# A change to a kernel

A Trainium2 kernel in raw Bass. Each change is traced through the code before it is run; then its result is given, and at the end why.

## The inputs

From the reference program:

~~~python
kernel_name = 'mk_cond_resid_d2_seqx_r4_60f772'
~~~

The reference program's inputs, by name, type and shape:

~~~text
x: float32 [4, 512, 512]
cond_2048: float32 [4, 512]
L0_cond_W_emb: float32 [512, 1024]
L0_cond_b_emb: float32 [1024]
L0_cond_g_norm: float32 [512]
L0_cond_W_qkv: float32 [512, 1536]
L0_cond_g_q: float32 [32]
L0_cond_g_k: float32 [32]
L0_cond_W_out: float32 [512, 512]
L1_cond_W_ih: float32 [512, 1536]
L1_cond_W_hh: float32 [512, 1536]
L1_cond_b_ih: float32 [1536]
L1_cond_b_hh: float32 [1536]
~~~

## The kernel

This version passes the check below. Parts that the changes do not touch are left out, as marked.

~~~python
from contextlib import ExitStack
import concourse.bass as bass
from concourse import mybir
ALU = mybir.AluOpType
ACT = mybir.ActivationFunctionType
F32 = mybir.dt.float32
F32R = mybir.dt.float32r
AX_X = mybir.AxisListType.X
P = 128
B, T, D = 4, 512, 512
HEADS = 16
DH = D // HEADS
KT = D // P
TT = T // P
G = HEADS // 4
EPS = 1e-6
BLK = P // B
QD = 32
N_TILES = G * TT
# ... lines 20 to 26 stand in the diff
        def sb(name, shape):
            return ctx.enter_context(nc.sbuf_tensor(name, shape, F32))
        def sem(name):
            return ctx.enter_context(nc.semaphore(name))
        wqkv = sb("wqkv", [P, KT, 3 * D])
# ... lines 32 to 38 stand in the diff
        condT = sb("condT", [P, KT, B])
        bembT = sb("bembT", [P, 2 * KT])
# ... lines 41 to 48 stand in the diff
        xr = sb("xr", [P, TT, D])
        xnT = sb("xnT", [P, KT, T])
        xT = sb("xT", [P, KT, T])
        ssq = sb("ssq", [P, TT])
        ms = sb("ms", [P, TT])
        half_neg = sb("half_neg", [P, 8])
        rstd = sb("rstd", [P, TT])
        sq = sb("sq", [P, 2, 2 * P])
        embT = sq[:, 0, :]
        qk_ss = sb("qk_ss", [P, 2, 8])
        qk_ms = sb("qk_ms", [P, 2, 8])
        qk_rs = sb("qk_rs", [P, 2, 8])
# ... lines 61 to 69 stand in the diff
        rexp = sb("rexp", [P, P])
        rT_sb = sb("rT_sb", [P, 2, T])
# ... lines 72 to 105 stand in the diff
            "ssq_done", "rstd_done", "modb_ready", "xr_ready", "xn_ps", "xnT_dve", "xnT_act", "x_ps",
            "xT_ready", "out_sent", "pool_waited",
# ... lines 108 to 119 stand in the diff
            nat = lambda w: w.rearrange("(k p) n -> p k n", p=P)
            sp.dma_start(xb[:], x[0].rearrange("(t p) f -> p t f", p=P)).then_inc(ld_x, 16)
            sp.dma_start(wemb, nat(W_emb)).then_inc(ld_emb, 16)
            sp.wait_ge(ld_emb, 16)
# ... lines 124 to 140 stand in the diff
                pool.wait_ge(semaphore, value)
                pool.sem_inc(s["pool_waited"], 1)
            nc.gpsimd.memset(ident[:], 0.0).then_inc(s["ident_zero"], 1)
            pool.wait_ge(s["ident_zero"], 1)
            nc.gpsimd.affine_select(out=ident[:], in_=ident[:], compare_op=ALU.not_equal, fill=1.0, base=0,
                                    pattern=[[-1, P]], channel_multiplier=1).then_inc(s["ident_ready"], 1)
            nc.gpsimd.memset(half_neg[:], -0.5).then_inc(s["half_ready"], 1)
            def rms_of_rows(batch):
                await_on_pool(s["ssq_done"], (batch + 1))
                nc.gpsimd.tensor_scalar(ms[:], ssq[:], D * EPS, None, ALU.add).then_inc(s["ms_done"], 1)
                await_on_pool(s["ms_done"], (batch + 1))
                nc.gpsimd.tensor_tensor(rstd[:], ms[:], half_neg[:, 0:TT], ALU.pow).then_inc(s["rstd_done"], 1)
            await_on_pool(s["half_ready"], 1)
# ... lines 154 to 162 stand in the diff
                    n1 = (b * N_TILES + (n + 1))
                    await_on_pool(s["ss_done"], n1)
                    nc.gpsimd.tensor_scalar(qk_ms[:, n % 2], qk_ss[:, n % 2], DH * EPS, None, ALU.add).then_inc(s["qkms_done"], 1)
                    await_on_pool(s["qkms_done"], n1)
                    nc.gpsimd.tensor_tensor(qk_rs[:, n % 2], qk_ms[:, n % 2], half_neg[:], ALU.pow).then_inc(s["qkrs_done"], 1)
                    await_on_pool(s["qkrs_done"], n1)
# ... lines 169 to 197 stand in the diff
                return nc.tensor.transpose(dst, src, ident[:])
            pe.wait_ge(ld_cond, 16 * (KT + 2))
            pe.wait_ge(ld_emb, 16)
            pe.wait_ge(s["pm_zero"], 1)
            for k in range(KT):
                for j in range(4):
                    last = nc.tensor.matmul(ps[QD * j:QD * j + B, PM, 0:2 * P], condT[:, k, :],
                                            wemb[:, k, :].rearrange("p (c j x) -> p c j x", c=2 * KT, j=4)[:, :, j, :],
                                            start=(k == 0), stop=(k == KT - 1), tile_position=(0, QD * j))
            last.then_inc(s["emb_done"], 1)
# ... lines 208 to 210 left out
            for b in range(B):
                for c in range(KT):
                    pe.wait_ge(s["x1_ready"], (b * KT + (c + 1)))
                    for t in range(TT):
                        if c == 0:
                            pe.wait_ge(s["xr_ready"], (b * TT + (t + 1)))
                        last = transpose(ps[:, SC[c], P * t:P * t + P], xr[:, t, P * c:P * c + P])
                    last.then_inc(s["xn_ps"], 1)
                for c in range(KT):
                    for t in range(TT):
                        last = transpose(ps[:, X_BANKS[c], P * t:P * t + P], xb[:, t, P * c:P * c + P])
                    last.then_inc(s["x_ps"], 1)
                pe.wait_ge(ld_wqkv, 16)
                def transpose_stack(qk, i, bank):
                    for hh in range(4):
                        last = nc.tensor.transpose(ps[:, bank, P * hh:P * hh + P].bitcast(F32R),
                                                   split[:, qk, hh].rearrange("p c d -> p (c d)"), ident_r[:])
                    last.then_inc(s[("tq_done", "tk_done")[qk]], 1)
                for slot in range(N_SLOTS):
# ... lines 230 to 263 left out
                    if 0 <= m - 1 < N_QUADS:
# ... lines 265 to 269 left out
                        for kc in range(TT):
                            for hh in range(4):
                                last = nc.tensor.matmul(
# ... lines 273 to 291 left out
                    for hh in range(4):
                        if 0 <= m < N_QUADS:
                            pe.wait_ge(s["exp_done"], (b * (4 * N_QUADS) + (4 * m + hh + 1)))
                            for kc in range(TT):
                                last = transpose(ps[:, SC[hh], P * kc:P * kc + P], probs[:, hh, P * kc:P * kc + P])
                            last.then_inc(s["pt_done"], 1)
# ... lines 298 to 310 left out
                pe.wait_ge(ld_wout, 16)
                pe.wait_ge(s["oT_ready"], (b * G + (G + 1)))
                for c in range(KT):
                    for k in range(KT):
                        last = nc.tensor.matmul(ps[:, SC[c], :], wout[:, k, P * c:P * c + P], oT[:, k, :],
                                                start=(k == 0), stop=(k == KT - 1))
# ... lines 317 to 388 stand in the diff
                act.dma_start(condT[:, k, :], cond[:, P * k:P * k + P].rearrange("b p -> p b"),
                             allow_slow_non_contiguous=True).then_inc(ld_cond, 16)
            act.dma_start(bembT[:], b_emb.rearrange("(k p) -> p k", p=P), allow_slow_non_contiguous=True).then_inc(ld_cond, 16)
            act.dma_start(gnT[:], g_norm.rearrange("(k p) -> p k", p=P), allow_slow_non_contiguous=True).then_inc(ld_cond, 16)
            for hh in range(4):
                act.dma_start(g_row[:, 0, hh, :], g_q.partition_broadcast(P)).then_inc(ld_g, 16)
                act.dma_start(g_row[:, 1, hh, :], g_k.partition_broadcast(P)).then_inc(ld_g, 16)
            def sum_squares():
                for t in range(TT):
                    last = nc.scalar.activation(xr[:, t, :], xb[:, t, :], ACT.Square, accum_out=ssq[:, t:t + 1])
                last.then_inc(s["ssq_done"], 1)
            act.wait_ge(ld_x, 16)
            sum_squares()
            act.wait_ge(ld_g, 128)
            nc.scalar.mul(g_row[:, 1], g_row[:, 1], DH ** 0.5).then_inc(s["gk_ready"], 1)
            for b in range(B):
                act.wait_ge(s["modb_ready"], (b + 1))
                for c in (1, 3):
                    act.wait_ge(s["xn_ps"], (b * KT + (c + 1)))
                    nc.scalar.activation(xnT[:, c, :], ps[:, SC[c], :], ACT.Identity, bias=mod_b[:, KT + c:KT + c + 1],
                                         scale=mod_b[:, c:c + 1]).then_inc(s["xnT_act"], 1)
# ... lines 410 to 414 left out
                for slot in range(N_SLOTS):
# ... lines 416 to 423 left out
                    def evacuate_stack(qk, i, bank):
                        g, t = divmod(i, TT)
                        act.wait_ge(s[("tq_done", "tk_done")[qk]], (b * N_TILES + (i + 1)))
                        nc.scalar.activation(stacks[:, g % 2, qk, :, P * t:P * t + P],
                                             ps[:, bank, :].rearrange("p (h t) -> p h t", h=4),
                                             ACT.Copy).then_inc(s[("qT_ready", "kT_ready")[qk]], 1)
# ... lines 430 to 434 left out
                    if 0 <= m - 1 < N_QUADS:
                        g, q = divmod(m - 1, TT)
                        act.wait_ge(s["rtr_done"], (b * N_QUADS + m))
                        nc.scalar.activation(rT_sb[:, g % 2, P * q:P * q + P], ps[:, PJ[slot % 2], 3 * P:4 * P],
                                             ACT.Copy).then_inc(s["r_ready"], 1)
                    if 0 <= m < N_QUADS:
                        for hh in range(4):
                            if hh == 2 and i < N_TILES:
                                evacuate_stack(1, i, PM)
                            act.wait_ge(s["max_done"], (b * (4 * N_QUADS) + (4 * m + hh + 1)))
                            nc.scalar.activation(probs[:, hh, :], ps[:, SC[hh], :], ACT.Exp,
                                                 bias=negmax[:, m % 2, hh:hh + 1],
                                                 accum_out=sums[:, m % 2, hh:hh + 1]).then_inc(s["exp_done"], 1)
                        for hh in (2, 3):
# ... lines 449 to 488 stand in the diff
                dve.wait_ge(s["rstd_done"], (batch + 1))
                for t in range(TT):
                    nc.vector.tensor_scalar(xr[:, t, :], xb[:, t, :], rstd[:, t:t + 1], None, ALU.mult).then_inc(s["xr_ready"], 1)
            nc.vector.memset(ps[:, PM, :], 0.0).then_inc(s["pm_zero"], 1)
            dve.wait_ge(s["ident_ready"], 1)
            nc.vector.tensor_copy(ident_r[:], ident[:]).then_inc(s["identr_ready"], 1)
            dve.wait_ge(ld_cond, 16 * (KT + 2))
            nc.vector.tensor_scalar_add(bembT[:, 0:KT], bembT[:, 0:KT], 1.0).then_inc(s["bemb1"], 1)
            nc.vector.tensor_scalar_mul(gnT[:], gnT[:], D ** 0.5).then_inc(s["gn_ready"], 1)
            over_rms(0)
# ... lines 499 to 503 left out
            for c in range(KT):
                nc.vector.tensor_scalar(mod_all[:, :, c], embT[:, QD * c:QD * c + B], bembT[:, c:c + 1], gnT[:, c:c + 1],
                                        ALU.add, ALU.mult)
                last = nc.vector.tensor_scalar(mod_all[:, :, KT + c], embT[:, QD * (KT + c):QD * (KT + c) + B],
# ... lines 508 to 510 left out
            for b in range(B):
# ... lines 512 to 534 left out
                for slot in range(N_SLOTS):
# ... lines 536 to 542 left out
                    if 0 <= m < N_QUADS:
                        for hh in range(4):
                            dve.wait_ge(s["s_done"], (b * (4 * N_QUADS) + (4 * m + hh + 1)))
                            nc.vector.reduce_max(negmax[:, m % 2, hh:hh + 1], ps[:, SC[hh], :], AX_X,
                                                 negate=True).then_inc(s["max_done"], 1)
                        for hh in (0, 1):
                            dve.wait_ge(s["pt_done"], (b * (4 * N_QUADS) + (4 * m + hh + 1)))
                            nc.vector.tensor_copy(probsT[:, hh, :, :].rearrange("p k q -> p (k q)"),
                                                  ps[:, SC[hh], :]).then_inc(s["ptev_dve"], 1)
                        dve.wait_ge(s["exp_done"], (b * (4 * N_QUADS) + (4 * m + 4)))
# ... lines 553 to 555 left out
                    if 0 <= m < N_QUADS:
                        dve.wait_ge(s["recip_done"], (b * N_QUADS + (m + 1)))
                        if m > 0:
                            dve.wait_ge(s["rtr_done"], (b * N_QUADS + m))
                        nc.vector.tensor_copy(rexp[:].rearrange("p (h d) -> p h d", d=DH),
                                              recip[:].unsqueeze(2).broadcast_to([P, 4, DH])).then_inc(s["rexp_done"], 1)
                    if 0 <= m - 1 < N_QUADS and (m - 1) % TT == TT - 1:
# ... lines 563 to 629 stand in the diff
    import numpy as _np
    import concourse.bacc as _bacc
    from concourse import mybir as _mybir
# ... lines 633 to 635 left out
    for name in _INS:
        a = _np.ascontiguousarray(inputs[name])
        arrays[f"in_{name}"] = a
        args.append(nc.dram_tensor(f"in_{name}", a.shape, _mybir.dt.from_np(a.dtype), kind="ExternalInput").ap())
    args.append(nc.dram_tensor("out_0", (B, T, D), F32, kind="ExternalOutput").ap())
# ... lines 641 to 643 left out
~~~

## The check

Each version is built for the chip and then run in the instruction-level simulator with its race detector on. The run must end, and the outputs must be finite and agree with the reference within bounds. A version can fail by a data race, a semaphore race, a deadlock, NaN or inf, wrong values, a read of memory that it has not written, or a refusal by the build. The simulator fills memory that was never written with NaN and refuses most reads of bytes that still belong to an earlier tile.

## Change 1, to the kernel above

~~~diff
--- before.py
+++ after.py
@@ -20,7 +20,13 @@
 N_QUADS = G * TT
 LAG = 6
 N_SLOTS = N_QUADS + LAG + 1
-OUT_STEP = BLK - 1
+N_BLK = T // BLK
+RING = 36
+HIST = 16
+ENTRY = 3 * 17
+GCOL = 3 * P
+CAND = 3 * P // 2
+ADD = 8
 def attention_gru_kernel(nc, x, cond, W_emb, b_emb, g_norm, W_qkv, g_q, g_k, W_out,
                          W_ih, W_hh, b_ih, b_hh, out):
     with ExitStack() as ctx:
@@ -32,7 +38,6 @@
         whh = wqkv
         wout = sb("wout", [P, KT, D])
         wih = sb("wih", [P, KT, 3 * D])
-        stacks = ctx.enter_context(nc.sbuf_tensor("stacks", [P, 2, 2, 4, T], F32R))
         ident = sb("ident", [P, P])
         ident_r = ctx.enter_context(nc.sbuf_tensor("ident_r", [P, P], F32R))
         g_row = sb("g_row", [P, 2, 4, DH])
@@ -41,8 +46,8 @@
         gnT = sb("gnT", [P, KT])
         mod_all = sb("mod_all", [P, B, 2 * KT])
         mod_b = sb("mod_b", [P, 2 * KT])
-        brz = sb("brz", [P, 2 * D])
-        binT = sb("binT", [P, KT])
+        b_in = sb("b_in", [P, GCOL])
+        b_hid = sb("b_hid", [P, GCOL])
         x1T = sb("x1T", [P, KT, B, T])
         wemb = x1T[:].rearrange("p k b t -> p (k b t)")[:, 0:KT * 2 * D].rearrange("p (k n) -> p k n", k=KT)
         xb = sb("xb", [P, TT, D])
@@ -61,9 +66,6 @@
         qn = sb("qn", [P, 2, 2 * P])
         norm_qk = sb("norm_qk", [P, 2, 2 * P])
         split = ctx.enter_context(nc.sbuf_tensor("split", [P, 2, 4, 4, DH], F32R))
-        v_sb = sb("v_sb", [P, G, TT, P])
-        probs = sb("probs", [P, 4, T])
-        probsT = sb("probsT", [P, 4, TT, P])
         negmax = sb("negmax", [P, 2, 4])
         sums = sb("sums", [P, 2, 4])
         recip = sb("recip", [P, 4])
@@ -72,34 +74,32 @@
         oT = sb("oT", [P, G, T])
         xr_flat = xr[:].rearrange("p a b -> p (a b)")
         xb_flat = xb[:].rearrange("p a b -> p (a b)")
-        gi = xr_flat[:, 0:3 * D]
-        brz2 = gi[:, 0:2 * D]
-        x1_blk = xb_flat[:, 0:D].rearrange("p (c r) -> p c r", c=KT)
-        out_blk = xb_flat[:, D:2 * D].rearrange("p (u r) -> p u r", r=BLK)
-        out_full = xb_flat[:, 2 * D:3 * D]
-        out_rows = xr_flat[:, 3 * D:4 * D]
-        gi_nT = xb_flat[:, 3 * D:4 * D].rearrange("p (t u) -> p t u", t=BLK)
-        state = sb("state", [P, 2, KT * B])
-        qT = sb("qT", [P, P])
+        gi_main = xr_flat[:, 0:B * GCOL].rearrange("p (b n) -> p b n", b=B)
+        gi_cand = oT[:].rearrange("p g t -> p (g t)")[:, 0:B * CAND].rearrange("p (b n) -> p b n", b=B)
+        out_rows = xb_flat[:, 0:D]
+        hist = xb_flat[:, D:D + HIST * ENTRY].rearrange("p (t e s) -> p t e s", e=17, s=3)
+        hist_flat = xb_flat[:, D:D + HIST * ENTRY]
         gate_cols = lambda ap, g, j: ap.rearrange("p (g c j x) -> p g c j x", c=KT, j=4, x=QD)[:, g, :, j, :]
-        t_r = sb("t_r", [P, 16])
-        t_z = sb("t_z", [P, 16])
-        n_new = sb("n_new", [P, 16])
-        w_n = sb("w_n", [P, 16])
-        n_plus_h = sb("n_plus_h", [P, 16])
-        h_minus_n = sb("h_minus_n", [P, 16])
-        z_part = sb("z_part", [P, 16])
-        wait_mark = sb("wait_mark", [P, 1])
+        rT = sb("rT", [P, P])
+        znT = sb("znT", [P, 2, P])
+        r_pair = sb("r_pair", [P, 16, 2])
+        v_pair = sb("v_pair", [P, 16, 2])
+        t_z = sb("t_z", [P, 2, 8])
+        half_pos = sb("half_pos", [P, 1])
+        z_trip = sb("z_trip", [P, 16, 3])
+        with ExitStack() as attention_only:
+            stacks = attention_only.enter_context(nc.sbuf_tensor("stacks", [P, 2, 2, 4, T], F32R))
+            probs = attention_only.enter_context(nc.sbuf_tensor("probs", [P, 4, T], F32))
+            probsT = attention_only.enter_context(nc.sbuf_tensor("probsT", [P, 4, TT, P], F32))
+            v_sb = attention_only.enter_context(nc.sbuf_tensor("v_sb", [P, G, TT, P], F32))
+        seeds = sb("seeds", [P, RING, GCOL])
         ps = ctx.enter_context(nc.psum_tensor("ps", [P, 8, 512], F32))
         SC, PO, PJ, PM = (0, 1, 2, 3), 4, (5, 6), 7
         pj = lambda n: SC[n] if n < 4 else PJ[n % 2]
         X_BANKS = (PO, PJ[0], PJ[1], PM)
-        RQ, Z, RV, ZT, GR, GZ, GN, PH = range(8)
-        rT_ps = ps[:, RV, 0:P]
-        v_ps = ps[:, RV, P:P + 16]
-        zT_ps = ps[:, ZT, 0:P]
-        (ld_cond, ld_emb, ld_wqkv, ld_wout, ld_wih, ld_whh, ld_bias, ld_bias2, ld_x, ld_g, st_out) = (
-            sem(n) for n in ("ld_cond", "ld_emb", "ld_wqkv", "ld_wout", "ld_wih", "ld_whh", "ld_bias", "ld_bias2",
+        GI_BANKS, ROW_BANK = (6, 7), 6
+        (ld_cond, ld_emb, ld_wqkv, ld_wout, ld_wih, ld_whh, ld_bias, ld_gi, ld_x, ld_g, st_out) = (
+            sem(n) for n in ("ld_cond", "ld_emb", "ld_wqkv", "ld_wout", "ld_wih", "ld_whh", "ld_bias", "ld_gi",
                              "ld_x", "ld_g", "st_out"))
         s = {n: sem(n) for n in (
             "ident_zero", "ident_ready", "identr_ready", "emb_done", "bemb1", "gn_ready", "pm_zero", "embT_done", "mod_ready", "gk_ready",
@@ -108,12 +108,27 @@
             "proj_done", "sq_done", "ss_done", "recip_done", "half_ready", "norm_done", "high_done", "split_ready", "ms_done", "qkms_done", "qkrs_done", "qn_done", "tq_done", "tk_done", "qT_ready", "kT_ready",
             "s_done", "max_done", "exp_done", "pt_done", "ptev_dve", "ptev_act",
             "rexp_done", "rtr_done", "r_ready", "pv_done", "oT_ready", "ox_ready", "y_done", "x1_ready",
-            "brz_ready",  "x1blk_ready", "gi_done", "gi_ready", "gin_ready", "inject_done",
-            "outblk_done", "outT_done", "outrow_ready", "outfull_ready",
-            "rq_done", "z_done", "rT_done", "qT_done", "zT_done",  "w_done", "v_done",
-            "sd_done", "zp_done", "h_ready", "tr_done", "tz_done", "n_done")}
-        b4 = lambda ap: ap.rearrange("p (c b) -> p c b", b=B)
-        from_block = lambda ap: ap.rearrange("p (c r) -> p c r", r=QD)[:, :, 0:B]
+            "bias_ready", "hid_n_ready", "pairs_ready", "banks_open", "gi_done", "gi_evac", "seeded", "h_a", "h_b",
+            "r_sum", "zna_sum", "znb_sum", "rT_ready", "znaT_ready", "znbT_ready", "tr_done", "r_ready_gru", "va_done", "vb_done",
+            "tza_done", "tzb_done", "za_done", "zb_done", "na_done", "nb_done", "out_added", "rows_ps", "rows_ready")}
+        def step_banks(step):
+            first = 3 * (step % 2)
+            return first, first + 1, first + 2
+        def seed_parts(block_no):
+            first, parts, done = block_no * BLK % RING, [], 0
+            while done < BLK:
+                count = min(BLK - done, RING - (first + done) % RING)
+                parts.append(((first + done) % RING, done, count))
+                done += count
+            return parts
+        def gi_landed(block_no):
+            return 16 * sum(4 * B * 2 * len(seed_parts(n)) for n in range(block_no + 1))
+        def elements(step, half):
+            first = step % HIST * ENTRY + 3 + 24 * half
+            return hist_flat[:, first:first + 24]
+        def next_elements(step, half):
+            first = (step + 1) % HIST * ENTRY + 3 + 24 * half - 1
+            return hist_flat[:, first:first + 24]
         block = ctx.enter_context(nc.Block())
         @block.sync
         def _(sp):
@@ -124,17 +139,35 @@
             sp.dma_start(wqkv[:], nat(W_qkv)).then_inc(ld_wqkv, 16)
             for b in range(B):
                 sp.wait_ge(s["xT_ready"], (b * KT + KT))
-                sp.dma_start(xb[:], x[bass.ds((b + 1) % B, 1), :, :].rearrange("o (t p) f -> p (o t) f", p=P)).then_inc(ld_x, 16)
-            sp.wait_ge(s["xr_ready"], (B + 1) * TT)
-            sp.dma_start(brz2, b_hh[0:2 * D].partition_broadcast(P)).then_inc(ld_bias2, 16)
-            sp.dma_start(gi[:, 2 * D:3 * D], b_hh[2 * D:3 * D].partition_broadcast(P)).then_inc(ld_bias2, 16)
-            for m in range(T // BLK):
-                sp.wait_ge(s["outrow_ready"], (m + 3))
+                if b < B - 1:
+                    sp.dma_start(xb[:], x[b + 1].rearrange("(t p) f -> p t f", p=P)).then_inc(ld_x, 16)
+            def send_gi(block_no, b):
+                for first, done, count in seed_parts(block_no):
+                    for j in range(4):
+                        rows = slice(QD * j + done, QD * j + done + count)
+                        hid, cand = QD * j + b, QD * j + 4 + b
+                        sp.dma_start(seeds[hid:hid + 1, first:first + count, :], gi_main[rows, b, :]).then_inc(ld_gi, 16)
+                        sp.dma_start(seeds[cand:cand + 1, first:first + count, CAND:GCOL],
+                                     gi_cand[rows, b, :]).then_inc(ld_gi, 16)
+            def send_rows(m):
+                sp.wait_ge(s["rows_ready"], KT * (m + 1))
                 for b in range(B):
-                    sp.dma_start(out[b, bass.ds(m * BLK, BLK), :], out_rows[BLK * b:BLK * b + BLK, :]).then_inc(st_out, 16)
-                sp.wait_ge(st_out, (m * (16 * B) + 16 * B))
-                sp.sem_inc(s["out_sent"], 1)
-            sp.wait_ge(st_out, 16 * B * T // BLK)
+                    sp.dma_start(out[b, m * BLK:m * BLK + BLK, :], out_rows[BLK * b:BLK * b + BLK, :]).then_inc(st_out, 16)
+            sp.wait_ge(s["pv_done"], B * N_QUADS)
+            sp.wait_ge(s["oT_ready"], B * G + 1)
+            for b in range(B):
+                sp.wait_ge(s["gi_evac"], 3 * (b + 1))
+                send_gi(0, b)
+            for m in range(N_BLK):
+                if m + 1 < N_BLK:
+                    sp.wait_ge(s["seeded"], (m + 2) * BLK - RING)
+                    for b in range(B):
+                        sp.wait_ge(s["gi_evac"], 3 * (B * (m + 1) + b + 1))
+                        send_gi(m + 1, b)
+                if m > 0:
+                    send_rows(m - 1)
+            send_rows(N_BLK - 1)
+            sp.wait_ge(st_out, 16 * B * N_BLK)
         @block.gpsimd
         def _(pool):
             def await_on_pool(semaphore, value):
@@ -154,9 +187,12 @@
             rms_of_rows(0)
             pool.dma_start(wout[:], W_out.rearrange("(k p) n -> p k n", p=P)).then_inc(ld_wout, 16)
             pool.dma_start(wih[:], W_ih.rearrange("(k p) n -> p k n", p=P)).then_inc(ld_wih, 16)
-            pool.dma_start(binT[:], b_ih[2 * D:3 * D].rearrange("(k p) -> p k", p=P),
-                           allow_slow_non_contiguous=True).then_inc(ld_bias, 16)
-            pool.dma_start(brz[:], b_ih[0:2 * D].partition_broadcast(P)).then_inc(ld_bias, 16)
+            for j in range(4):
+                quarter = slice(QD * j, QD * j + QD)
+                for tile, source in ((b_in, b_ih), (b_hid, b_hh)):
+                    pool.dma_start(tile[quarter, :].rearrange("p (n x) -> p n x", x=QD),
+                                   source.rearrange("(n j x) -> j n x", j=4, x=QD)[j].partition_broadcast(QD)
+                                   ).then_inc(ld_bias, 16)
             await_on_pool(s["gk_ready"], 1)
             for b in range(B):
                 for n in range(N_TILES):
@@ -169,29 +205,14 @@
                     nc.gpsimd.tensor_tensor(norm_qk[:, n % 2].rearrange("p (h d) -> p h d", d=DH),
                                             g_row[:].rearrange("p a h d -> p (a h) d"),
                                             qk_rs[:, n % 2, :].unsqueeze(2).broadcast_to([P, 8, DH]), ALU.mult).then_inc(s["norm_done"], 1)
-                rms_of_rows(b + 1)
+                if b < B - 1:
+                    rms_of_rows(b + 1)
                 await_on_pool(s["oT_ready"], (b * G + (G + 1)))
                 await_on_pool(s["xT_ready"], (b * KT + KT))
                 nc.gpsimd.tensor_tensor(xT[:].rearrange("p k t -> p (k t)"), xT[:].rearrange("p k t -> p (k t)"),
                                         oT[:].rearrange("p k t -> p (k t)"), ALU.add).then_inc(s["ox_ready"], 1)
             await_on_pool(s["proj_done"], B * N_TILES)
             pool.dma_start(whh[:], W_hh.rearrange("(k p) n -> p k n", p=P)).then_inc(ld_whh, 16)
-            def copy_x1(first):
-                nc.gpsimd.tensor_copy(x1_blk.rearrange("p c (b t) -> p (c b) t", b=B),
-                                      x1T[:].rearrange("p c b t -> p (c b) t")[:, :, bass.ds(first, BLK)]
-                                      ).then_inc(s["x1blk_ready"], 1)
-            for c in range(KT):
-                await_on_pool(s["x1_ready"], B * KT + c + 1)
-                first_copy = nc.gpsimd.tensor_copy(x1_blk[:, c, :].rearrange("p (b t) -> p b t", b=B), x1T[:, c, :, 0:BLK])
-            first_copy.then_inc(s["x1blk_ready"], 1)
-            await_on_pool(s["gi_done"], 1)
-            copy_x1(BLK)
-            for m in range(T // BLK):
-                await_on_pool(s["gi_done"], (m + 2))
-                copy_x1((m + 2) % (T // BLK) * BLK)
-                await_on_pool(s["outblk_done"], (m * BLK + BLK))
-                await_on_pool(s["outT_done"], (m + 1))
-                nc.gpsimd.tensor_copy(out_full, out_blk.rearrange("p u r -> p (u r)")).then_inc(s["outfull_ready"], 1)
         @block.tensor
         def _(pe):
             def transpose(dst, src):
@@ -317,72 +338,80 @@
                     last.then_inc(s["y_done"], 1)
             pe.wait_ge(ld_wih, 16)
             pe.wait_ge(ld_whh, 16)
-            WIDE = [(gate, lo, lo + 192, k) for gate in range(2) for lo in (0, 192) for k in range(KT)]
-            NARROW_RZ = [(gate, 384, D, k) for gate in range(2) for k in range(KT)]
-            N_GATE = [(2, P * c, P * c + P, k) for c in range(KT) for k in range(KT)]
-            narrow = NARROW_RZ + N_GATE
-            N_SINGLE = 2 * (BLK - 1 - len(WIDE)) - len(narrow)
-            PIECES_OF_STEP = ([[piece] for piece in WIDE]
-                              + [narrow[2 * i:2 * i + 2] for i in range((len(narrow) - N_SINGLE) // 2)]
-                              + [[piece] for piece in narrow[len(narrow) - N_SINGLE:]])
-            def gi_pieces(pieces):
-                for gate, lo, hi, k in pieces:
-                    weights = wih[:, k, D * gate + lo:D * gate + hi]
-                    lhsT, rhs = (weights, x1_blk[:, k, :]) if gate == 2 else (x1_blk[:, k, :], weights)
-                    last = nc.tensor.matmul(ps[:, (GR, GZ, GN)[gate], lo:hi], lhsT, rhs, start=(k == 0), stop=(k == KT - 1))
+            def gi_piece(k, gates, b, block_no, bank):
+                first, width = (0, 2 * P) if gates == GATES_RZ else (2 * P, P)
+                for j in range(4):
+                    last = nc.tensor.matmul(ps[QD * j:QD * j + QD, bank, first:first + width],
+                                            x1T[:, k, b, BLK * block_no:BLK * block_no + BLK],
+                                            gate_cols(wih[:, k, :], gates, j), start=(k == 0), stop=(k == KT - 1),
+                                            tile_position=(0, QD * j))
                 return last
-            def inject(bank, width, gates, u):
+            GATES_RZ, GATE_N = slice(0, 2), 2
+            PIECES = [[(k, GATES_RZ)] for k in range(KT)] + [[(0, GATE_N), (1, GATE_N)], [(2, GATE_N), (3, GATE_N)]]
+            def hidden_side(bank, gates, chunks, step, half):
+                for k in (2 * half, 2 * half + 1):
+                    first = step % HIST * ENTRY + 3 * (1 + B * k) + 1
+                    for j in range(4):
+                        weights = whh[:, k, :].rearrange("p (g c j x) -> p g c j x", c=KT, j=4, x=QD)[:, gates, chunks, j, :]
+                        last = nc.tensor.matmul(ps[QD * j:QD * j + B, bank, 0:P],
+                                                hist_flat[:, first:first + 3 * B - 2:3], weights,
+                                                start=False, stop=False, skip_group_check=True, tile_position=(0, QD * j))
+                return last
+            R_GATE, ZN_GATES = 0, slice(1, 3)
+            ALL_CHUNKS, CHUNKS_A, CHUNKS_B = slice(0, 4), slice(0, 2), slice(2, 4)
+            pe.wait_ge(s["x1_ready"], (B + 1) * KT)
+            for bank in range(6):
                 for j in range(4):
-                    last = nc.tensor.matmul(ps[QD * j:QD * j + B, bank, 0:width], ident[:, u::BLK], gate_cols(gi, gates, j),
-                                            start=True, stop=False, tile_position=(0, QD * j))
+                    last = nc.tensor.matmul(ps[QD * j:QD * j + B, bank, 0:P], ident[:, 0:B], ident[:],
+                                            start=True, stop=True, tile_position=(0, QD * j))
+            last.then_inc(s["banks_open"], 1)
+            for b in range(B):
+                if b >= 2:
+                    pe.wait_ge(s["gi_evac"], 3 * (b - 1))
+                for piece in PIECES:
+                    for k, gates in piece:
+                        last = gi_piece(k, gates, b, 0, GI_BANKS[b % 2])
+                last.then_inc(s["gi_done"], 1)
+            def rows_of_block(m, c):
+                for b in range(B):
+                    last = nc.tensor.matmul(ps[BLK * b:BLK * b + BLK, ROW_BANK, P * c:P * c + P],
+                                            x1T[:, c, b, BLK * m:BLK * m + BLK], ident[:], start=True, stop=True,
+                                            tile_position=(0, BLK * b))
                 return last
-            def add_hidden_side(bank, width, gates, prev):
-                for k in range(KT):
-                    for j in range(4):
-                        last = nc.tensor.matmul(ps[QD * j:QD * j + B, bank, 0:width], prev[:, B * k:B * k + B],
-                                                gate_cols(whh[:, k, :], gates, j), start=False, stop=(k == KT - 1),
-                                                tile_position=(0, QD * j))
-                return last
-            R_AND_N, Z_ONLY = slice(0, 3, 2), 1
-            def output_rows():
-                for c in range(KT):
-                    last = transpose(ps[:, PH, P * c:P * c + P], out_full[:, P * c:P * c + P])
-                return last
-            pe.wait_ge(s["x1blk_ready"], 1)
-            gi_pieces(WIDE + narrow).then_inc(s["gi_done"], 1)
-            pe.wait_ge(s["gi_ready"], 1)
-            pe.wait_ge(ld_bias2, 16 * 2)
-            pe.wait_ge(s["qT_done"], 1)
-            inject(RQ, 2 * P, R_AND_N, 0)
-            pe.wait_ge(s["zT_done"], 1)
-            inject(Z, P, Z_ONLY, 0).then_inc(s["inject_done"], 1)
-            for m in range(T // BLK):
-                for u in range(BLK):
-                    t1 = (m * BLK + (u + 1))
-                    t2 = (m * BLK + (u + 2))
-                    pe.wait_ge(s["h_ready"], t1)
-                    add_hidden_side(RQ, 2 * P, R_AND_N, state[:, (u - 1) % 2, :]).then_inc(s["rq_done"], 1)
-                    add_hidden_side(Z, P, Z_ONLY, state[:, (u - 1) % 2, :]).then_inc(s["z_done"], 1)
-                    if u == BLK - 1:
-                        pe.wait_ge(s["gi_ready"], (m + 2))
-                    pe.wait_ge(s["qT_done"], t2)
-                    inject(RQ, 2 * P, R_AND_N, (u + 1) % BLK)
-                    if u == 0:
-                        pe.wait_ge(s["x1blk_ready"], (m + 2))
-                        pe.wait_ge(s["gin_ready"], (m + 1))
-                    if u < BLK - 1:
-                        last = gi_pieces(PIECES_OF_STEP[u])
-                    if u == BLK - 2:
+            for step in range(T):
+                m, u = divmod(step, BLK)
+                r_bank, zna_bank, znb_bank = step_banks(step)
+                pe.wait_ge(s["seeded"], step + 1)
+                pe.wait_ge(s["h_a"], step + 1)
+                hidden_side(r_bank, R_GATE, ALL_CHUNKS, step, 0)
+                hidden_side(zna_bank, ZN_GATES, CHUNKS_A, step, 0)
+                pe.wait_ge(s["h_b"], step + 1)
+                hidden_side(r_bank, R_GATE, ALL_CHUNKS, step, 1).then_inc(s["r_sum"], 1)
+                hidden_side(zna_bank, ZN_GATES, CHUNKS_A, step, 1).then_inc(s["zna_sum"], 1)
+                hidden_side(znb_bank, ZN_GATES, CHUNKS_B, step, 0)
+                hidden_side(znb_bank, ZN_GATES, CHUNKS_B, step, 1).then_inc(s["znb_sum"], 1)
+                if m + 1 < N_BLK and u < 6 * B:
+                    b, i = divmod(u, 6)
+                    if i == 0:
+                        pe.wait_ge(s["gi_evac"], 3 * (B * (m + 1) + b - 1))
+                        if b == 0 and m >= 2:
+                            pe.wait_ge(s["rows_ready"], KT * (m - 1))
+                    for k, gates in PIECES[i]:
+                        last = gi_piece(k, gates, b, m + 1, GI_BANKS[b % 2])
+                    if i == 5:
                         last.then_inc(s["gi_done"], 1)
-                    pe.wait_ge(s["zT_done"], t2)
-                    inject(Z, P, Z_ONLY, (u + 1) % BLK).then_inc(s["inject_done"], 1)
-                    if u == OUT_STEP:
-                        pe.wait_ge(s["outfull_ready"], (m + 1))
-                        pe.wait_ge(s["outrow_ready"], (m + 1))
-                        output_rows().then_inc(s["outT_done"], 1)
-            pe.wait_ge(s["outfull_ready"], T // BLK + 1)
-            pe.wait_ge(s["outrow_ready"], T // BLK + 1)
-            output_rows().then_inc(s["outT_done"], 1)
+                if m > 0 and 24 <= u < 24 + KT:
+                    if u == 24:
+                        pe.wait_ge(s["out_added"], BLK // ADD * m)
+                        if m + 1 == N_BLK:
+                            pe.wait_ge(s["rows_ready"], KT * (m - 1))
+                        else:
+                            pe.wait_ge(s["gi_evac"], 3 * (B * (m + 1) + 3))
+                    rows_of_block(m - 1, u - 24).then_inc(s["rows_ps"], 1)
+            pe.wait_ge(s["out_added"], T // ADD)
+            pe.wait_ge(s["rows_ready"], KT * (N_BLK - 1))
+            for c in range(KT):
+                rows_of_block(N_BLK - 1, c).then_inc(s["rows_ps"], 1)
         @block.scalar
         def _(act):
             for k in range(KT):
@@ -449,40 +478,55 @@
                             act.wait_ge(s["pt_done"], (b * (4 * N_QUADS) + (4 * m + hh + 1)))
                             nc.scalar.activation(probsT[:, hh, :, :].rearrange("p k q -> p (k q)"), ps[:, SC[hh], :],
                                                  ACT.Copy).then_inc(s["ptev_act"], 1)
-                act.wait_ge(ld_x, (b * 16 + 32))
-                sum_squares()
-            act.wait_ge(ld_bias, 16 * 2)
-            def evacuate_gi_n():
-                for c in range(KT):
-                    last = nc.scalar.activation(gi_nT[:, :, B * c:B * c + B].rearrange("p t b -> p b t"),
-                                                ps[:, GN, P * c:P * c + P].rearrange("p (b t) -> p b t", b=B),
-                                                ACT.Identity, bias=binT[:, c:c + 1])
-                return last
-            def evacuate_rows():
-                return nc.scalar.activation(out_rows, ps[:, PH, :], ACT.Copy)
-            act.wait_ge(s["gi_done"], 1)
-            evacuate_gi_n().then_inc(s["gin_ready"], 1)
-            for m in range(T // BLK):
-                for u in range(BLK):
-                    t1 = (m * BLK + (u + 1))
-                    t2 = (m * BLK + (u + 2))
-                    act.wait_ge(s["rT_done"], t1)
-                    nc.scalar.activation(b4(t_r[:]), from_block(rT_ps), ACT.Tanh, scale=0.5).then_inc(s["tr_done"], 1)
-                    act.wait_ge(s["v_done"], t1)
-                    nc.scalar.activation(n_new[:], v_ps, ACT.Tanh).then_inc(s["n_done"], 1)
-                    act.wait_ge(s["zT_done"], t2)
-                    nc.scalar.activation(b4(t_z[:]), from_block(zT_ps), ACT.Tanh, scale=0.5).then_inc(s["tz_done"], 1)
-                act.wait_ge(s["gi_done"], (m + 2))
-                evacuate_gi_n().then_inc(s["gin_ready"], 1)
-                act.wait_ge(s["outT_done"], (m + 1))
-                act.wait_ge(s["out_sent"], (m + 1))
-                evacuate_rows().then_inc(s["outrow_ready"], 1)
-            act.wait_ge(s["outT_done"], T // BLK + 1)
-            act.wait_ge(s["out_sent"], T // BLK + 1)
-            evacuate_rows().then_inc(s["outrow_ready"], 1)
+                if b < B - 1:
+                    act.wait_ge(ld_x, (b * 16 + 32))
+                    sum_squares()
+            def seed(step):
+                nc.scalar.activation(ps[:, 3 * (step % 2):3 * (step % 2) + 3, 0:P],
+                                     seeds[:, step % RING, :].rearrange("p (u n) -> p u n", u=3),
+                                     ACT.Copy).then_inc(s["seeded"], 1)
+            def copy_rows(c):
+                nc.scalar.activation(out_rows[:, P * c:P * c + P], ps[:, ROW_BANK, P * c:P * c + P],
+                                     ACT.Copy).then_inc(s["rows_ready"], 1)
+            act.wait_ge(s["banks_open"], 1)
+            act.wait_ge(s["pairs_ready"], 1)
+            act.wait_ge(ld_gi, gi_landed(0))
+            seed(0)
+            seed(1)
+            for step in range(T):
+                m, u = divmod(step, BLK)
+                act.wait_ge(s["rT_ready"], step + 1)
+                nc.scalar.activation(r_pair[:, :, 1].rearrange("p (c b) -> p c b", b=B), rT[:].rearrange("p (c r) -> p c r", r=QD)[:, :, 0:B],
+                                     ACT.Tanh, scale=0.5).then_inc(s["tr_done"], 1)
+                act.wait_ge(s["tr_done"], step + 1)
+                nc.scalar.activation(r_pair[:, :, 1], r_pair[:, :, 1], ACT.Identity, bias=half_pos[:],
+                                     scale=0.5).then_inc(s["r_ready_gru"], 1)
+                for half, names in ((0, ("znaT_ready", "tza_done", "va_done", "na_done")),
+                                    (1, ("znbT_ready", "tzb_done", "vb_done", "nb_done"))):
+                    transposed, tz_name, v_name, n_name = names
+                    act.wait_ge(s[transposed], step + 1)
+                    nc.scalar.activation(t_z[:, half, :], znT[:, half, 0:16:2], ACT.Tanh, scale=0.5).then_inc(s[tz_name], 1)
+                    act.wait_ge(s[v_name], step + 1)
+                    nc.scalar.activation(elements(step, half).rearrange("p (e s) -> p e s", s=3)[:, :, 0:3:2],
+                                         v_pair[:, 8 * half:8 * half + 8, 1].unsqueeze(2).broadcast_to([P, 8, 2]),
+                                         ACT.Tanh).then_inc(s[n_name], 1)
+                if step + 2 < T:
+                    if (step + 2) % BLK == 0:
+                        act.wait_ge(ld_gi, gi_landed((step + 2) // BLK))
+                    seed(step + 2)
+                if m > 0 and u >= 28:
+                    c = u - 28
+                    if c == 0:
+                        act.wait_ge(st_out, 16 * B * (m - 1))
+                    act.wait_ge(s["rows_ps"], KT * (m - 1) + KT)
+                    copy_rows(c)
+            act.wait_ge(st_out, 16 * B * (N_BLK - 1))
+            for c in range(KT):
+                act.wait_ge(s["rows_ps"], KT * N_BLK)
+                copy_rows(c)
         @block.vector
         def _(dve):
-            prime = (("x1_ready", KT), ("oT_ready", 1), ("outrow_ready", 1), ("out_sent", 2))
+            prime = (("x1_ready", KT), ("oT_ready", 1))
             for name, count in prime:
                 dve.sem_inc(s[name], count)
             def over_rms(batch):
@@ -563,67 +607,111 @@
                         dve.wait_ge(s["pv_done"], (b * N_QUADS + m))
                         dve.wait_ge(s["r_ready"], (b * N_QUADS + m))
                         nc.vector.tensor_tensor(oT[:, (m - 1) // TT, :], ps[:, PO, :], rT_sb[:, (m - 1) // TT % 2, :], ALU.mult).then_inc(s["oT_ready"], 1)
-                over_rms(b + 1)
+                if b < B - 1:
+                    over_rms(b + 1)
                 dve.wait_ge(s["ox_ready"], (b + 1))
                 for c in range(KT):
                     dve.wait_ge(s["y_done"], (b * KT + (c + 1)))
                     nc.vector.tensor_tensor(x1T[:, c, bass.ds(b, 1), :], ps[:, SC[c]:SC[c] + 1, :], xT[:, c:c + 1, :],
                                             ALU.add).then_inc(s["x1_ready"], 1)
-            dve.wait_ge(s["x1_ready"], (B + 1) * KT)
-            dve.wait_ge(ld_bias, 16 * 2)
-            dve.wait_ge(ld_bias2, 16 * 2)
-            nc.vector.tensor_tensor(brz[:], brz[:], brz2, ALU.add).then_inc(s["brz_ready"], 1)
-            nc.vector.memset(ps[:, RQ, :], 0.0).then_inc(s["qT_done"], 1)
-            nc.vector.memset(out_full, 0.0).then_inc(s["outfull_ready"], 1)
-            nc.vector.memset(ps[:, Z, :], 0.0).then_inc(s["zT_done"], 1)
-            nc.vector.tensor_copy(state[:, 1, :], condT[:].rearrange("p k b -> p (k b)")).then_inc(s["h_ready"], 1)
-            dve.wait_ge(s["brz_ready"], 1)
-            def evacuate_gi_rz():
-                nc.vector.tensor_tensor(gi[:, 0:D], ps[:, GR, :], brz[:, 0:D], ALU.add)
-                return nc.vector.tensor_tensor(gi[:, D:2 * D], ps[:, GZ, :], brz[:, D:2 * D], ALU.add)
-            dve.wait_ge(s["gi_done"], 1)
-            evacuate_gi_rz().then_inc(s["gi_ready"], 1)
-            dve.wait_ge(s["h_ready"], 1)
-            for m in range(T // BLK):
-                for u in range(BLK):
-                    t1 = (m * BLK + (u + 1))
-                    t2 = (m * BLK + (u + 2))
-                    prev, new = state[:, (u - 1) % 2, :], state[:, u % 2, :]
-                    if u == BLK - 1:
-                        dve.wait_ge(s["inject_done"], t1)
-                        dve.wait_ge(s["gi_done"], (m + 2))
-                        evacuate_gi_rz().then_inc(s["gi_ready"], 1)
-                    dve.wait_ge(s["rq_done"], t1)
-                    nc.vector.transpose(rT_ps, ps[:, RQ, 0:P]).then_inc(s["rT_done"], 1)
-                    nc.vector.transpose(qT[:], ps[:, RQ, P:2 * P]).then_inc(s["qT_done"], 1)
-                    if u == 0:
-                        dve.wait_ge(s["gin_ready"], (m + 1))
-                    dve.wait_ge(s["tr_done"], t1)
-                    dve.wait_ge(s["qT_done"], t2)
-                    nc.vector.scalar_tensor_tensor(out=b4(w_n[:]), in0=b4(t_r[:]), scalar=1.0, in1=from_block(qT[:]),
-                                                   op0=ALU.add, op1=ALU.mult).then_inc(s["w_done"], 1)
-                    dve.wait_ge(s["w_done"], t1)
-                    nc.vector.scalar_tensor_tensor(out=v_ps, in0=w_n[:], scalar=0.5, in1=gi_nT[:, u, :],
-                                                   op0=ALU.mult, op1=ALU.add).then_inc(s["v_done"], 1)
-                    dve.wait_ge(s["z_done"], t1)
-                    nc.vector.transpose(zT_ps, ps[:, Z, 0:P]).then_inc(s["zT_done"], 1)
-                    dve.wait_ge(s["n_done"], t1)
-                    nc.vector.tensor_tensor(h_minus_n[:], prev, n_new[:], ALU.subtract)
-                    nc.vector.tensor_tensor(n_plus_h[:], n_new[:], prev, ALU.add).then_inc(s["sd_done"], 1)
-                    dve.wait_ge(s["sd_done"], t1)
-                    nc.vector.memset(wait_mark[:], 0.0)
-                    dve.wait_ge(s["tz_done"], t1)
-                    nc.vector.scalar_tensor_tensor(out=z_part[:], in0=h_minus_n[:], scalar=0.5, in1=t_z[:],
-                                                   op0=ALU.mult, op1=ALU.mult).then_inc(s["zp_done"], 1)
-                    dve.wait_ge(s["zp_done"], t1)
-                    nc.vector.scalar_tensor_tensor(out=new, in0=n_plus_h[:], scalar=0.5, in1=z_part[:],
-                                                   op0=ALU.mult, op1=ALU.add).then_inc(s["h_ready"], 1)
-                    dve.wait_ge(s["h_ready"], t2)
-                    if u == 0:
-                        dve.wait_ge(s["outfull_ready"], (m + 1))
-                    nc.vector.tensor_tensor(out_blk[:, :, u:u + 1], new.unsqueeze(2),
-                                            x1T[:].rearrange("p c b t -> p (c b) t")[:, :, bass.ds(m * BLK + u, 1)],
-                                            ALU.add).then_inc(s["outblk_done"], 1)
+            dve.wait_ge(ld_bias, 16 * 8)
+            nc.vector.tensor_tensor(b_in[:, 0:2 * P], b_in[:, 0:2 * P], b_hid[:, 0:2 * P], ALU.add).then_inc(s["bias_ready"], 1)
+            halves = lambda ap: ap.rearrange("p (h n) -> p h n", h=2)
+            gate_of_main = lambda b, g: gi_main[:, b, P:3 * P].rearrange("p (h g n) -> p h g n", h=2, g=2)[:, :, g, :]
+            for b in range(B):
+                nc.vector.tensor_copy(gate_of_main(b, 1), halves(b_hid[:, 2 * P:3 * P]))
+            nc.vector.memset(half_pos[:], 0.5)
+            nc.vector.memset(r_pair[:], 0.0)
+            nc.vector.memset(z_trip[:, :, 0], 0.0)
+            nc.vector.memset(hist_flat, 0.0).then_inc(s["hid_n_ready"], 1)
+            dve.wait_ge(s["hid_n_ready"], 1)
+            nc.vector.tensor_copy(hist[:, 0, 1:17, 1], condT[:].rearrange("p k b -> p (k b)"))
+            nc.vector.memset(z_trip[:, :, 1], -1.0).then_inc(s["pairs_ready"], 1)
+            dve.wait_ge(s["pairs_ready"], 1)
+            dve.sem_inc(s["h_a"], 1)
+            dve.sem_inc(s["h_b"], 1)
+            def evacuate_gi(b, part, bank):
+                psum = ps[:, bank, P * part:P * part + P]
+                bias = b_in[:, P * part:P * part + P]
+                if part == 0:
+                    op = nc.vector.tensor_tensor(gi_main[:, b, 0:P], psum, bias, ALU.add)
+                elif part == 1:
+                    op = nc.vector.tensor_tensor(gate_of_main(b, 0), halves(psum), halves(bias), ALU.add)
+                else:
+                    op = nc.vector.tensor_tensor(gi_cand[:, b, :].rearrange("p (k n) -> p k n", k=3)[:, 0::2, :],
+                                                 halves(psum), halves(bias), ALU.add)
+                op.then_inc(s["gi_evac"], 1)
+            def add_out(first):
+                at = first % HIST
+                entries = (at + 1) % HIST
+                x1_part = x1T[:].rearrange("p c b t -> p (c b) t")[:, :, first:first + ADD]
+                if entries + ADD <= HIST:
+                    pieces = ((0, ADD, entries),)
+                else:
+                    pieces = ((0, HIST - entries, entries), (HIST - entries, ADD, 0))
+                for lo, hi, entry in pieces:
+                    h_part = hist[:, entry:entry + hi - lo, 1:17, 1].rearrange("p t e -> p e t")
+                    last = nc.vector.tensor_tensor(x1_part[:, :, lo:hi], x1_part[:, :, lo:hi], h_part, ALU.add)
+                last.then_inc(s["out_added"], 1)
+            for b in range(B):
+                dve.wait_ge(s["gi_done"], b + 1)
+                for part in range(3):
+                    evacuate_gi(b, part, GI_BANKS[b % 2])
+            for step in range(T):
+                m, u = divmod(step, BLK)
+                r_bank, zna_bank, znb_bank = step_banks(step)
+                def transpose_zn(half, bank):
+                    return nc.vector.transpose(
+                        znT[:, half, :].rearrange("p (r k b s) -> p k r s b", r=4, k=4, b=B, s=2), ps[:, bank, 0:P])
+                def candidate(half):
+                    first = 16 * half
+                    return nc.vector.tensor_tensor_scan(
+                        v_pair[:].rearrange("p e s -> p (e s)")[:, first:first + 16],
+                        r_pair[:].rearrange("p e s -> p (e s)")[:, first:first + 16],
+                        znT[:, half, 16:32], 0.0, ALU.mult, ALU.add)
+                def z_gate(half):
+                    return nc.vector.tensor_scalar(z_trip[:, 8 * half:8 * half + 8, 2], t_z[:, half, :], 0.5, 0.5,
+                                                   ALU.mult, ALU.add)
+                def new_state(half):
+                    return nc.vector.tensor_tensor_scan(
+                        next_elements(step, half), z_trip[:].rearrange("p e s -> p (e s)")[:, 24 * half:24 * half + 24],
+                        elements(step, half), 0.0, ALU.mult, ALU.add)
+                dve.wait_ge(s["r_sum"], step + 1)
+                nc.vector.transpose(rT[:], ps[:, r_bank, 0:P]).then_inc(s["rT_ready"], 1)
+                dve.wait_ge(s["zna_sum"], step + 1)
+                transpose_zn(0, zna_bank).then_inc(s["znaT_ready"], 1)
+                dve.wait_ge(s["r_ready_gru"], step + 1)
+                dve.wait_ge(s["znaT_ready"], step + 1)
+                candidate(0).then_inc(s["va_done"], 1)
+                dve.wait_ge(s["tza_done"], step + 1)
+                z_gate(0).then_inc(s["za_done"], 1)
+                dve.wait_ge(s["za_done"], step + 1)
+                dve.wait_ge(s["na_done"], step + 1)
+                new_state(0).then_inc(s["h_a"], 1)
+                dve.wait_ge(s["znb_sum"], step + 1)
+                transpose_zn(1, znb_bank).then_inc(s["znbT_ready"], 1)
+                dve.wait_ge(s["znbT_ready"], step + 1)
+                candidate(1).then_inc(s["vb_done"], 1)
+                dve.wait_ge(s["tzb_done"], step + 1)
+                z_gate(1).then_inc(s["zb_done"], 1)
+                dve.wait_ge(s["zb_done"], step + 1)
+                dve.wait_ge(s["nb_done"], step + 1)
+                new_state(1).then_inc(s["h_b"], 1)
+                if m + 1 < N_BLK:
+                    for b in range(B):
+                        if 0 <= u - 6 * (b + 1) < 3:
+                            if u == 6 * (b + 1):
+                                dve.wait_ge(s["gi_done"], B * (m + 1) + b + 1)
+                                if b == 0:
+                                    dve.wait_ge(ld_gi, gi_landed(m))
+                            evacuate_gi(b, u - 6 * (b + 1), GI_BANKS[b % 2])
+                if step % ADD == 1 and step > ADD:
+                    dve.wait_ge(s["h_a"], step)
+                    dve.wait_ge(s["h_b"], step)
+                    add_out(step - 1 - ADD)
+            dve.wait_ge(s["h_a"], T + 1)
+            dve.wait_ge(s["h_b"], T + 1)
+            add_out(T - ADD)
 _INS = ["x", "cond_2048", "L0_cond_W_emb", "L0_cond_b_emb", "L0_cond_g_norm", "L0_cond_W_qkv", "L0_cond_g_q",
         "L0_cond_g_k", "L0_cond_W_out", "L1_cond_W_ih", "L1_cond_W_hh", "L1_cond_b_ih", "L1_cond_b_hh"]
 def kernel(**inputs):
~~~

### Trace

1. Hunks, in order.
- Constants: `RING = 36`, `HIST = 16`, `ENTRY = 51`, `GCOL = 384`, `CAND = 192`, `ADD = 8`.
- Buffers: `brz`, `binT`, `state`, `qT` and small GRU tiles go. `b_in`, `b_hid`, `rT`, `znT`, `r_pair`, `v_pair`, `t_z`, `z_trip` and `seeds` come. Four attention tiles move into an inner ExitStack, and `hist`, `gi_main`, `gi_cand` alias `xb`, `xr`, `oT`.
- Semaphores: `ld_gi`, `h_a`, `h_b`, `seeded`, `gi_evac`, `rows_ps` and others.
- SP: DMAs scatter gi into `seeds`, then send rows.
- Pool: bias loads; `copy_x1` goes.
- PE: banks 0-5 opened once, `hidden_side` with start=False, gi into banks 6/7, rows into 6.
- ACT: seeds PSUM, tanh, rows. DVE: transposes, scans, `add_out`. Priming of `outrow_ready` and `out_sent` goes.

2. Space. Removed: 4096+16+128+512+448+4 = 5204 B. Added outside `seeds`: 3072+512+1024+128+128+64+4+192 = 5124 B. `seeds` takes 36·384·4 = 55296 B over the freed 32768+8192+8192+8192 = 57344 B. By these sizes the total falls by 80 B below a version that builds.

3. Are the bytes under `seeds` free? SP waits `pv_done` 64 and `oT_ready` 17 (prime 1 + 16), then `gi_evac` 3, which DVE raises after every batch. PE has then finished its reads of `stacks`, `probs`, `probsT` and `v_sb`. Closed.

4. The seed copy reads all 128 partitions, but DMAs write only rows 32j+b (all 384) and 32j+4+b (columns 192:384). Is anything NaN? The other bytes lie in tiles that attention filled with finite data; `stacks`, `probs` and `probsT` are seen written on all partitions, while the `v_sb` writer is left out. The vector transpose works on 32×32 blocks, so rows 8-31 land only in free positions 8-31 of a block. `gi_cand` piece k=1 is never evacuated; it holds old `oT` values and feeds only the unused z slot of rows 4-7.

5. Layout. `hidden_side` with gates 1:3 and chunks 0:2 gives z(64), n(64). `gate_of_main` places columns 128-192 z, 192-256 hidden n, 256-320 z, 320-384 hidden n, which matches. `b_in` as (g c) x per quarter j matches `gate_cols`. The znT output puts row r·8+s·4+b, column block k, at r·32+k·8+b·2+s. For r=0, `0:16:2` is z and 16:32 is (hidden n, input n) pairs. The candidate scan with `r_pair`=(0,r) gives hn, then r·hn+gi_n, in slot 1. Correct.

6. State scan: multipliers (0,-1,z), data (n,h,n) give n, h-n, z(h-n)+n. Output index 3e+2 begins at offset 2 and lands at 3e+4, slot 1 of element e. Half 1 starts at 26, the slot 2 of element 7 in the next entry; does it clobber n of the next step? ACT writes that after `va_done`, which follows `r_sum`, which follows PE's `h_b` wait. Ordered. The top index is 50 < 51, and `hist` ends at 512+816 = 1328 of 2048.

7. PE reads `hist_flat[:, first:first + 3 * B - 2:3]`, slot 1, while ACT may write slots 0 and 2 of the same elements. The bytes are disjoint. This is safe for an exact detector.

8. Accumulation onto ACT data. PSUM notes in the Trainium skill say ACT writes leave the bits alone and a matmul without `first_mm` adds where the bit is set. `banks_open` sets columns 0:128 on rows 0-3 of each quadrant in banks 0-5, and no later start touches those banks. ACT waits `banks_open`. The seeded value is kept.

9. Bank ordering. Seed(s+2) writes three banks after ACT waited `rT_ready`, `znaT_ready`, `znbT_ready` at s+1. PE works in the other three; DVE has finished these. No collision.

10. Ring. Block 1 occupies slots 32-35 and 0-27; SP waits `seeded` 28, so seeds 0-27 are read. Block 2 waits 60. Generally the last overwritten seed is (m+2)·32-37, covered. `ld_gi` at block 0 is 16·32 = 512; block 1 cannot send before seeding began behind that wait, so no later increment fills it. DVE waits `gi_landed(m)` before rewriting `gi_main`.

11. Progress. Act step 30 needs `gi_landed(1)`. PE issues gi at u=0..23, DVE evacuates b=3 at u=24-26, giving `gi_evac` 24; SP sends. At step 62 block 2 is needed, and SP sends it before `send_rows(0)`. Rows(0) are copied at steps 60-63. At step 92 ACT waits `st_out` 64, which SP meets after step 63. Last: ACT waits 64·15, and `send_rows(14)` waits `rows_ready` 60, met in m=15. No cycle.

12. Bank 6. At m=1, u=24 PE waits `gi_evac` 3·(8+3)=33, i.e. b=2 evacuated at u=18-20. At m=2, u=0 it waits `rows_ready` 4. Each b waits for the evacuation two back. For m=15 it waits `rows_ready` 56. Bank 7 alternates likewise. Each gi start clears only finished groups.

13. `add_out`: step 9 adds 0-7 from entries 1-8; step 17 adds 8-15 from 9-15 and 0. Entry 1 is rewritten at step 16, after step 9. Steps 9..505 give 63 additions, the tail 64, equal to `T // ADD`. `wait_ge(h_a, step)` covers state step-2. gi reads of the block ended before `gi_done`, which DVE waited on.

14. DVE neighbours. `za_done`, `na_done`, `znaT_ready` separate dependent pairs. `b_in` add is followed by the later `pairs_ready` wait on the in-order queue. `rT`, `znT` and `v_pair` are rewritten only after ACT's `r_ready_gru`, `tza_done`, `na_done` chain. Both scan inputs start at partition 0.

15. Removed waits. Priming of `outrow_ready` and `out_sent` went with their users. x loads in SP's loop fall to three and each is waited for. `over_rms` and `rms_of_rows` are guarded alike. `ld_bias` reaches 8·16 = 128.

16. Legality. The znT destination has four free dimensions against a flat [P,128] source, and a seeds DMA pairs [1,count,384] with [count,384]. Element counts agree, and the SBUF notes in the Trainium skill describe four-dimensional element patterns. The skill does not say whether the builder compares shapes; this stays a residual risk.

17. Weighing: no ordering, count or value fault was found. The riskiest new access is PE adding onto ACT-seeded banks, closed by the `banks_open` matmuls and `pe.wait_ge(s["seeded"], step + 1)`. The forecast is a pass, with a small chance of a build refusal on the operands of step 16.

Verdict before the run: it passes the check (chance of passing: 80 in 100).

### Result

The version read memory that it had not written, or went out of bounds.

~~~text
RuntimeError: Attempt to read data for sbuf tensor seeds (id: 52) accessed memory that's potentially conflicting with
  - stacks (line 91, 
~~~

## Trying a fix

The message says that a read of `seeds` (id 52) touched bytes still belonging to `stacks` (line 91); the rest is cut. In `seed(step)` ACT reads `seeds[:, step % RING, :]`: 128 partitions, 384 columns. `send_gi` writes, for each j, rows 32j+0 to 32j+3 whole and rows 32j+4 to 32j+7 only from column 192. Rows 32j+8 to 32j+31 and the other half-rows keep their old owner. Placing `seeds` over the closed `attention_only` tiles set this off; step 4 asked only whether those bytes are finite. The repair must write all of `seeds` after attention's last reads and before the first DMA. DVE's set-up fits: `y_done` 16 lies behind it and every `gi_evac` ahead. Narrowing the read would leave PSUM rows unseeded for the full-partition transposes, though those rows feed no used result.

~~~diff
--- before.py
+++ after.py
@@ -621,4 +621,5 @@
             for b in range(B):
                 nc.vector.tensor_copy(gate_of_main(b, 1), halves(b_hid[:, 2 * P:3 * P]))
+            nc.vector.memset(seeds[:], 0.0)
             nc.vector.memset(half_pos[:], 0.5)
             nc.vector.memset(r_pair[:], 0.0)
~~~

The memset makes all 55296 bytes per partition belong to `seeds`, and no space is added. It follows PE's last attention reads through `y_done`; the later `hid_n_ready` wait covers its completion before any `gi_evac` lets SP send. No count changes. Zeros reach only unused rows and half-rows. The remaining risk is a second fault in the recurrence, which the first seed read had kept from running; a pass is likelier than not. Chance of passing: 77 in 100.

The patched version passed the check.

The pass confirms that writing all of `seeds` once cures the fault for the check; the patched version was not run on a chip. The memset gives up no part of the change and adds no semaphore: it completes ahead of the DMAs through `hid_n_ready` and `gi_evac`. The run does not show whether the waits on `pv_done` and `oT_ready` are still needed. By the code the memset changes no result that is used, so it only quiets the check. The try's "must write all of `seeds`" is stronger than the rule: only the bytes that the DMAs leave out needed another writer. That no engine still uses the old tiles at the memset rests partly on left-out lines, the writer of `v_sb` among them; the passing run reported no race there.

## Why change 1 failed

The deciding rule stands in the check: most reads of bytes that still belong to an earlier tile are refused. Before the change, the attention tiles stayed allocated on `ctx`, so no printed tile took over their bytes, and `gi`, a view of `xr`, was filled on all partitions. By the code a chip's output would not be harmed by this fault (not run): the surplus rows and half-rows feed no used result.

On a chip. Only the checker objects to this; by the code and the pages no harm to the result on a chip follows (not run).

The trace in hindsight. Step 4 went wrong. It found the exact mismatch, "The seed copy reads all 128 partitions, but DMAs write only rows 32j+b (all 384) and 32j+4+b (columns 192:384)", then asked only whether the leftovers were NaN. The check, printed before the change, refuses such a read even where the bytes are finite.

Step 3 argued from the waits that the attention readers had finished, which is order and not ownership, so its "Closed" settled only half the question. Step 17's "no ordering, count or value fault was found" passed over the ownership rule, and its forecast of a pass was wrong. Step 16's worry about operand shapes was not the fault: the patched version keeps those operands and passes. The sums of step 2 recount correctly.

To carry over. When a tile is allocated over freed tiles, compare the partitions and columns each reader takes with those written under the new name; finite leftovers and finished old readers do not satisfy a checker that tracks ownership of bytes.
